# A change to a kernel

A Trainium2 kernel in Tile for eight cores. Each change is traced through the code before it is run; then its result is given, and at the end why.

## The inputs

From the reference program:

~~~python
kernel_name = 'mk_xattn_ffn_d1_seqx_r8_16c7c4'
~~~

The reference program's inputs, by name, type and shape, before any split over the cores:

~~~text
x: bfloat16 [4, 256, 256]
ctx_1024: bfloat16 [4, 256, 128]
L0_xattn_in_proj_w: bfloat16 [256, 128]
L0_xattn_conv_w: bfloat16 [256, 1, 4]
L0_xattn_conv_b: bfloat16 [256]
L0_xattn_x_proj_w: bfloat16 [40, 256]
L0_xattn_dt_proj_w: bfloat16 [256, 8]
L0_xattn_dt_proj_b: bfloat16 [256]
L0_xattn_A_log: bfloat16 [256, 16]
L0_xattn_D: bfloat16 [256]
L0_ffn_gate_w: bfloat16 [256, 16]
L0_ffn_expert_bias: bfloat16 [16]
L0_ffn_shared_gate_w: bfloat16 [256, 128]
L0_ffn_shared_up_w: bfloat16 [256, 128]
L0_ffn_shared_down_w: bfloat16 [128, 256]
L0_ffn_experts_gate_up: bfloat16 [16, 256, 256]
L0_ffn_experts_down: bfloat16 [16, 128, 256]
~~~

## The kernel

This version passes the check below.

~~~python
from concourse import bass, mybir
from concourse.libnrt import get_dma_mask_from_physical, PhysicalAddress, logical_to_physical_core_id
BF = mybir.dt.bfloat16
F32 = mybir.dt.float32
AF = mybir.ActivationFunctionType
OP = mybir.AluOpType
EN = mybir.EngineType
def input_shard_spec():
    b = ("core_a", "core_b")
    return {
        "x": (b, "hbm", None),
        "ctx_1024": (b, None, None),
        "L0_xattn_dt_proj_w": ("hbm", None),
        "L0_xattn_dt_proj_b": ("hbm",),
        "L0_xattn_A_log": ("hbm", None),
        "L0_xattn_D": ("hbm",),
    }
def _phys(rank_on_chip, arm):
    first = arm.logical - arm.logical % 8
    return logical_to_physical_core_id(first + rank_on_chip, arm.node_id_4 & 1, trn_type="TRN2")
def kernel(tc, ins, outs):
    nc = tc.nc
    out = outs[0]
    V, S, T, G = nc.vector, nc.scalar, nc.tensor, nc.gpsimd
    w = {k[3:]: v for k, v in ins.items() if k.startswith("L0_")}
    order = {EN.PE, EN.Activation, EN.DVE, EN.Pool, EN.SP}
    with (
        tc.sbuf_pool(name="sb", bufs=1) as P,
        tc.sbuf_pool(name="rot", bufs=3) as R,
        tc.psum_pool(name="psb", bufs=6) as PB,
        tc.psum_pool(name="psa", bufs=1) as PA,
        tc.manual_schedule(engines=order),
    ):
        def bank(shape, dtype=F32):
            return PB.tile(shape, dtype, name="bank", tag="b")
        idt = P.tile([128, 128], BF, name="idt")
        G.memset(idt[:], 1.0)
        G.affine_select(out=idt[:], in_=idt[:], compare_op=OP.is_equal, fill=0.0, base=0,
                        pattern=[[-1, 128]], channel_multiplier=1)
        X = P.tile([128, 2, 128], BF, name="X")
        GA = P.tile([128, 3, 256], BF, name="GA")
        GB = P.tile([128, 4, 256], BF, name="GB")
        junk = P.tile([128, 512], BF, name="junk")
        V.memset(junk[:], 0.0)
        V.memset(GA[:].bitcast(mybir.dt.uint32), 0)
        V.memset(GB[:].bitcast(mybir.dt.uint32), 0)
        xin = P.tile([128, 2, 260], BF, name="xin")
        V.memset(xin[:, :, 0:3], 0.0)
        dA = P.tile([128, 3, 2, 256], F32, name="dA")
        V.memset(dA[:, :, :, 0:1], 0.0)
        def dummy(n, width=512):
            t = bank([128, 512])
            for _ in range(n):
                T.matmul(t[:, 0:width], lhsT=junk[:, 0:128], rhs=junk[:, 0:width], start=True, stop=True)
        cw = P.tile([128, 2, 4], BF, name="cw")
        inp = P.tile([128, 2, 128], BF, name="inp")
        ctx = P.tile([128, 2, 128], BF, name="ctx")
        xp = P.tile([40, 256], BF, name="xp")
        x = P.tile([128, 256], BF, name="x")
        dtw = P.tile([128, 8], BF, name="dtw")
        cb = P.tile([128, 2], BF, name="cb")
        dtb = P.tile([128, 1], BF, name="dtb")
        alog = P.tile([16, 128], BF, name="alog")
        dsk = P.tile([128, 1], BF, name="dsk")
        gw = P.tile([128, 2, 16], BF, name="gw")
        eb = P.tile([128, 16], BF, name="eb")
        wgu = P.tile([128, 17, 2, 256], BF, name="wgu")
        wdn = P.tile([128, 17, 256], BF, name="wdn")
        nc.sync.dma_start(ctx[:], ins["ctx_1024"].rearrange("o (c p) m -> p (o c) m", p=128))
        S.dma_start(inp[:], w["xattn_in_proj_w"].rearrange("(c p) m -> p c m", p=128))
        S.preload_act_table_set("silu_and_others")
        nc.sync.dma_start(cw[:], w["xattn_conv_w"].rearrange("(c p) o k -> p c (o k)", p=128))
        nc.sync.dma_start(xp[:], w["xattn_x_proj_w"][:, :])
        nc.sync.dma_start(dtw[:], w["xattn_dt_proj_w"][:, :])
        nc.sync.dma_start(cb[:], w["xattn_conv_b"].rearrange("(c p) -> p c", p=128), allow_slow_non_contiguous=True)
        nc.sync.dma_start(x[:], ins["x"].rearrange("o p d -> p (o d)"))
        nc.sync.dma_start(dtb[:], w["xattn_dt_proj_b"].rearrange("(p o) -> p o", o=1))
        nc.sync.dma_start(alog[:], w["xattn_A_log"].rearrange("(g e) n -> g (e n)", e=8))
        nc.sync.dma_start(dsk[:], w["xattn_D"].rearrange("(p o) -> p o", o=1))
        nc.sync.dma_start(gw[:], w["ffn_gate_w"].rearrange("(c p) e -> p c e", p=128))
        nc.sync.dma_start(eb[:], w["ffn_expert_bias"][:].partition_broadcast(128))
        nc.sync.dma_start(wgu[:, 16, :, 0:128], w["ffn_shared_gate_w"].rearrange("(c p) j -> p c j", p=128))
        nc.sync.dma_start(wgu[:, 16, :, 128:256], w["ffn_shared_up_w"].rearrange("(c p) j -> p c j", p=128))
        for e in range(0, 16, 4):
            nc.sync.dma_start(wgu[:, e:e + 4], w["ffn_experts_gate_up"][e:e + 4].rearrange("e (c p) j -> p e c j", p=128))
        nc.sync.dma_start(wdn[:, 16], w["ffn_shared_down_w"][:, :])
        for e in range(0, 16, 8):
            nc.sync.dma_start(wdn[:, e:e + 8], w["ffn_experts_down"][e:e + 8].rearrange("e p d -> p e d"))
        with tc.collective(replica_groups=[list(range(8))], shared_outs=[X[:], GA[:], GB[:]], sems=3) as cc:
            s_x, s_a, s_b = cc.sems
            mh = P.tile([128, 1], F32, name="mh")
            G.memset(mh[:], -0.5)
            pid = V.partition_id()
            h = pid % 2
            dg = P.tile([128, 2, 4, 128], BF, name="dg")
            G.tensor_tensor(dg[:, 1], idt[:].unsqueeze(1).to_broadcast([128, 4, 128]),
                            cw[:, 1].unsqueeze(2).to_broadcast([128, 4, 128]), OP.mult)
            rep = P.tile([128, 16 * 8, 16], BF, name="rep")
            G.tensor_copy(rep[:], idt[:].unsqueeze(2).to_broadcast([128, 128, 16]))
            repf = rep[:].rearrange("p (g e) n -> p g (e n)", g=16)
            red = P.tile([128, 248], BF, name="red")
            G.memset(red[:], 1.0)
            G.affine_select(out=red[:], in_=red[:], compare_op=OP.is_ge, fill=0.0, base=16 * 120,
                            pattern=[[-16, 248]], channel_multiplier=1)
            G.affine_select(out=red[:], in_=red[:], compare_op=OP.is_ge, fill=0.0, base=-16 * 120 + 15,
                            pattern=[[16, 248]], channel_multiplier=-1)
            dD = P.tile([128, 128], BF, name="dD")
            G.tensor_tensor(dD[:], idt[:], dsk[:].to_broadcast([128, 128]), OP.mult)
            dummy(4)
            psc = bank([128, 256], BF)
            for j in range(2):
                T.transpose(psc[:, j * 128:(j + 1) * 128], ctx[:, j], idt[:])
            psi = bank([128, 256], BF)
            for j in range(2):
                T.transpose(psi[:, j * 128:(j + 1) * 128], inp[:, j], idt[:])
            cT = P.tile([128, 256], BF, name="cT")
            V.tensor_copy(cT[:], psc[:])
            iT = P.tile([128, 256], BF, name="iT")
            S.copy(iT[:], psi[:])
            cwf = P.tile([128, 4], F32, name="cwf")
            V.tensor_copy(cwf[:], cw[:, 0])
            for k in range(2):
                V.tensor_scalar(dg[:, 0, k], idt[:], cwf[:, k:k + 1], None, OP.mult)
            pxi = []
            for c in range(2):
                pxi.append(bank([128, 256]))
                T.matmul(pxi[c][:], lhsT=iT[:, c * 128:(c + 1) * 128], rhs=cT[:], start=True, stop=True)
            S.copy(xin[:, 0, 3:259], pxi[0][:])
            for k in range(2, 4):
                V.tensor_scalar(dg[:, 0, k], idt[:], cwf[:, k:k + 1], None, OP.mult)
            V.tensor_copy(xin[:, 1, 3:259], pxi[1][:])
            pst = bank([128, 2, 48], BF)
            psd = bank([8, 128], BF)
            psv = []
            for c in range(2):
                psv.append(bank([128, 256]))
                for k in range(4):
                    T.matmul(psv[c][:], lhsT=dg[:, c, k], rhs=xin[:, c, k:k + 256], start=(k == 0), stop=(k == 3))
                if c == 0:
                    T.transpose(psd[:], dtw[:], idt[:])
                    for j in range(2):
                        T.transpose(pst[:, j, 0:40], xp[:, j * 128:(j + 1) * 128], idt[0:40, 0:40])
            dtT = P.tile([8, 128], BF, name="dtT")
            V.tensor_copy(dtT[:], psd[:])
            pxd = bank([128, 2, 128])
            for c in range(2):
                T.matmul(pxd[:, c], lhsT=xp[0:8, c * 128:(c + 1) * 128], rhs=dtT[:], start=True, stop=True)
            xBC = P.tile([128, 2, 2, 8, 16], BF, name="xBC")
            for c in range(2):
                V.tensor_copy(xBC[:, c, 0], pst[:, c, 8:24].unsqueeze(1).to_broadcast([128, 8, 16]))
            xdt = P.tile([128, 2, 128], BF, name="xdt")
            V.tensor_copy(xdt[:], pxd[:])
            for c in range(2):
                V.tensor_copy(xBC[:, c, 1], pst[:, c, 24:40].unsqueeze(1).to_broadcast([128, 8, 16]))
            u = P.tile([128, 2, 256], BF, name="u")
            for c in range(2):
                S.activation(u[:, c], psv[c][:], AF.Silu, bias=cb[:, c:c + 1])
            S.preload_act_table_set("natural_log_exp_and_others")
            psl = bank([128, 16], BF)
            T.transpose(psl[:], alog[:], idt[0:16, 0:16])
            psdt = bank([128, 256])
            for c in range(2):
                T.matmul(psdt[:], lhsT=xdt[:, c], rhs=u[:, c], start=(c == 0), stop=(c == 1))
            psBC = [bank([128, 256]) for _ in range(2)]
            for i in range(2):
                for c in range(2):
                    T.matmul(psBC[i][:], lhsT=xBC[:, c, i].rearrange("p e n -> p (e n)"), rhs=u[:, c],
                             start=(c == 0), stop=(c == 1))
            al = P.tile([128, 16], F32, name="al")
            V.tensor_copy(al[:], psl[:])
            uo = u[:, bass.ds(h, 1)].rearrange("p o l -> p (o l)")
            uown = P.tile([128, 256], BF, name="uown")
            V.tensor_copy(uown[:], uo)
            mn = P.tile([128, 256], F32, name="mn")
            V.tensor_scalar(mn[:], psdt[:], dtb[:], 40.0, OP.add, OP.min)
            vb = P.tile([128, 256], BF, name="vb")
            V.tensor_scalar(vb[:], psdt[:], dtb[:], None, OP.add)
            BC = P.tile([128, 2, 256], BF, name="BC")
            V.tensor_copy(BC[:, 0], psBC[0][:])
            V.tensor_copy(BC[:, 1], psBC[1][:])
            S.activation(mn[:], mn[:], AF.Exp)
            ea = P.tile([128, 16], F32, name="ea")
            S.activation(ea[:], al[:], AF.Exp)
            lnb = P.tile([128, 256], BF, name="lnb")
            S.activation(lnb[:], mn[:], AF.Ln, bias=1.0)
            st = P.tile([128, 6], F32, name="st")
            V.bn_stats(st[:], x[:])
            nA = P.tile([128, 16], F32, name="nA")
            V.tensor_scalar(nA[:], ea[:], -1.0, None, OP.mult)
            dd = P.tile([128, 2, 256], BF, name="dd")
            V.tensor_tensor(dd[:, 0], vb[:], lnb[:], OP.max)
            V.tensor_tensor(dd[:, 1], dd[:, 0], uown[:], OP.mult)
            mv = P.tile([128, 2], F32, name="mv")
            V.bn_aggr(mv[:], st[:])
            Md = P.tile([128, 2, 128], BF, name="Md")
            G.memset(Md[:, 1], -1.0 / 256.0)
            G.tensor_scalar(Md[:, 0], idt[:], -1.0 / 256.0, None, OP.add)
            onb = P.tile([128, 128], BF, name="onb")
            G.memset(onb[:], 1.0)
            gwh = P.tile([128, 2, 16], BF, name="gwh")
            G.tensor_scalar(gwh[:], gw[:], 0.5, None, OP.mult)
            ebf = P.tile([128, 16], F32, name="ebf")
            G.tensor_copy(ebf[:], eb[:])
            py = PA.tile([128, 256], F32, name="py", tag="acc")
            prs, scs, bus, sts = {}, {}, {}, {}
            def both(i):
                return BC[:, i].unsqueeze(1).to_broadcast([128, 2, 256])
            def do_rep(q):
                prs[q] = [bank([128, 2, 256]) for _ in range(2)]
                for i in range(2) if q == 0 else (None,):
                    for j in range(2):
                        if i is None:
                            T.matmul(prs[q][j][:], lhsT=repf[:, 2 * q + j], rhs=dd[:], start=True, stop=True)
                        else:
                            T.matmul(prs[q][j][:, i], lhsT=repf[:, 2 * q + j], rhs=dd[:, i], start=True, stop=True)
            def do_dur(q):
                dur = R.tile([128, 2, 256], BF, name="dur")
                for j in range(2):
                    S.copy(dur[:, j], prs[q][j][:, 1])
                bus[q] = R.tile([128, 2, 256], BF, name="bu")
                G.tensor_tensor(bus[q][:], dur[:], both(0), OP.mult)
            def do_exp(q, js=(0, 1)):
                for j in js:
                    S.activation(dA[:, q % 3, j, 1:256], prs[q][j][:, 0, 1:256], AF.Exp,
                                 scale=nA[:, 2 * q + j:2 * q + j + 1])
            def do_scan(q):
                sts[q] = R.tile([128, 2, 256], BF, name="st_")
                V.tensor_tensor_scan(sts[q][:].rearrange("p j l -> p (j l)"),
                                     dA[:, q % 3].rearrange("p j l -> p (j l)"),
                                     bus[q][:].rearrange("p j l -> p (j l)"), 0.0, OP.mult, OP.add)
            def do_c(q):
                scs[q] = R.tile([128, 2, 256], BF, name="sc_")
                V.tensor_tensor(scs[q][:], sts[q][:], both(1), OP.mult)
            def do_red(q):
                for j in range(2):
                    g = 2 * q + j
                    T.matmul(py[:], lhsT=red[:, 120 - 8 * g:248 - 8 * g], rhs=scs[q][:, j], start=False, stop=(g == 15))
            do_rep(0)
            do_rep(1)
            do_exp(0, (0,))
            bus[0] = R.tile([128, 2, 256], BF, name="bu")
            bus[1] = R.tile([128, 2, 256], BF, name="bu")
            for j in range(2):
                V.tensor_tensor(bus[0][:, j], prs[0][j][:, 1], BC[:, 0], OP.mult)
            dur1 = R.tile([128, 2, 256], BF, name="dur")
            S.copy(dur1[:, 1], prs[1][1][:, 1])
            G.tensor_tensor(bus[1][:, 1], dur1[:, 1], BC[:, 0], OP.mult)
            V.tensor_tensor(bus[1][:, 0], prs[1][0][:, 1], BC[:, 0], OP.mult)
            do_exp(0, (1,))
            do_exp(1)
            T.matmul(py[:], lhsT=dD[:], rhs=uown[:], start=True, stop=False)
            do_rep(2)
            do_scan(0)
            psx = bank([128, 2, 128], BF)
            for c in range(2):
                T.transpose(psx[:, c], x[:, c * 128:(c + 1) * 128], idt[:])
            pcm = bank([128, 16])
            for c in range(2):
                T.matmul(pcm[:], lhsT=onb[:], rhs=gwh[:, c], start=(c == 0), stop=(c == 1))
            xT = P.tile([128, 2, 128], BF, name="xT")
            cm = P.tile([128, 16], F32, name="cm")
            zt = P.tile([128, 256], F32, name="zt")
            ze = P.tile([128, 256], F32, name="ze")
            sz = P.tile([128, 256], F32, name="sz")
            zr = P.tile([128, 4], F32, name="zr")
            for q in range(1, 8):
                if q + 1 < 8:
                    do_dur(q + 1)
                    do_exp(q + 1)
                if q + 2 < 8:
                    do_rep(q + 2)
                if q > 5:
                    dummy(2)
                do_scan(q)
                do_c(q - 1)
                do_red(q - 1)
                if q == 2:
                    S.copy(xT[:], psx[:])
                    S.copy(cm[:], pcm[:])
                    G.tensor_scalar(zr[:, 0:1], mv[:, 1:2], 1e-5, None, OP.add)
                    G.tensor_tensor(zr[:, 1:2], zr[:, 0:1], mh[:], OP.pow)
                    G.tensor_tensor(zr[:, 2:3], zr[:, 1:2], mv[:, 0:1], OP.mult)
                    G.tensor_scalar(zr[:, 3:4], zr[:, 1:2], -1.0, None, OP.mult)
                if q == 3:
                    G.tensor_scalar(zt[:], x[:], zr[:, 1:2], zr[:, 2:3], OP.mult, OP.subtract)
                if q == 6:
                    S.activation(ze[:], x[:], AF.Exp, scale=zr[:, 3:4], bias=zr[:, 2:3])
                    S.activation(ze[:], ze[:], AF.Ln, bias=1.0)
                    S.activation(ze[:], ze[:], AF.Exp, scale=-1.0)
                    S.preload_act_table_set("silu_and_others")
                    G.tensor_tensor(sz[:], zt[:], ze[:], OP.mult)
            dummy(1)
            do_c(7)
            do_red(7)
            snd = P.tile([128, 128], BF, name="snd")
            oth = bass.ds((1 - h) * 128, 128)
            own = bass.ds(h * 128, 128)
            V.tensor_tensor(snd[:], py[:, oth], sz[:, oth], OP.mult)
            V.tensor_tensor(X[:, bass.ds(h, 1)].rearrange("p o l -> p (o l)"), py[:, own], sz[:, own], OP.mult)
            for arm in tc.SwitchCoreId([EN.Pool], n=512):
                me = arm.pa
                hh = me.phys & 1
                to = PhysicalAddress.from_phys(me.phys ^ 1)
                cc.remote_dma(X[:, hh], snd[:], remote_sem=s_x, pid=to.pnc, routing_id=to.rid,
                              dma_engine_mask=get_dma_mask_from_physical(me.phys, to.phys))
            px = [bank([128, 128]) for _ in range(2)]
            for c in range(2):
                for k in range(2):
                    T.matmul(px[c][:], lhsT=Md[:, c ^ k], rhs=xT[:, k], start=(k == 0), stop=False)
            pl = bank([128, 16])
            for k in range(2):
                T.matmul(pl[:], lhsT=xT[:, k], rhs=gwh[:, k], start=(k == 0), stop=False)
            dummy(4)
            cc.wait_inc(s_x, 16, acquire=[X[:]])
            x1 = PA.tile([128, 256], F32, name="x1", tag="res")
            T.matmul(x1[:], lhsT=idt[:], rhs=x[:], start=True, stop=False)
            for c in range(2):
                for k in range(2):
                    T.matmul(px[c][:], lhsT=Md[:, c ^ k], rhs=X[:, k], start=False, stop=(k == 1))
            for c in range(2):
                T.matmul(x1[:, c * 128:(c + 1) * 128], lhsT=X[:, c], rhs=idt[:], start=False, stop=(c == 1))
            for k in range(2):
                T.matmul(pl[:], lhsT=X[:, k], rhs=gwh[:, k], start=False, stop=(k == 1))
            xb = P.tile([128, 2, 128], BF, name="xb")
            V.tensor_copy(xb[:, 0], px[0][:])
            S.copy(xb[:, 1], px[1][:])
            st2 = P.tile([128, 6], F32, name="st2")
            V.bn_stats(st2[:], x1[:])
            mv2 = P.tile([128, 2], F32, name="mv2")
            V.bn_aggr(mv2[:], st2[:])
            r = P.tile([128, 2], F32, name="r")
            G.tensor_scalar(r[:, 0:1], mv2[:, 1:2], 1e-5, None, OP.add)
            G.tensor_tensor(r[:, 1:2], r[:, 0:1], mh[:], OP.pow)
            rr = r[:, 1:2]
            nl = P.tile([128, 16], F32, name="nl")
            V.scalar_tensor_tensor(nl[:], cm[:], mv2[:, 0:1], pl[:], OP.mult, OP.subtract)
            sg = P.tile([128, 16], F32, name="sg")
            S.activation(sg[:], nl[:], AF.Tanh, scale=rr)
            V.tensor_scalar(sg[:], sg[:], -0.5, 0.5, OP.mult, OP.add)
            sel = P.tile([128, 16], F32, name="sel")
            V.tensor_tensor(sel[:], sg[:], ebf[:], OP.add)
            m8 = P.tile([128, 8], F32, name="m8")
            V.max(m8[:], sel[:])
            cbu = P.tile([128, 16], F32, name="cbu")
            cs = P.tile([128, 1], F32, name="cs")
            V.scalar_tensor_tensor(cbu[:], sel[:], m8[:, 1:2], sg[:], OP.is_ge, OP.mult, accum_out=cs[:])
            V.tensor_scalar(cs[:], cs[:], 1e-20, None, OP.add)
            V.reciprocal(cs[:], cs[:])
            cr = P.tile([128, 17], F32, name="cr")
            V.tensor_scalar(cr[:, 0:16], cbu[:], cs[:], rr, OP.mult, OP.mult)
            V.tensor_copy(cr[:, 16:17], rr)
            units = [[16, 0]] + [[e, e + 1] for e in range(1, 15, 2)] + [[15]]
            NU = len(units)
            pgs, hss, hts = {}, {}, {}
            def do_gu(i):
                es = units[i]
                n = len(es)
                pgs[i] = bank([128, 2, 256])
                step = es[1] - es[0] if n > 1 else 1
                if step == 1:
                    for c in range(2):
                        T.matmul(pgs[i][:, 0:n], lhsT=xb[:, c], rhs=wgu[:, es[0]:es[0] + n, c],
                                 start=(c == 0), stop=(c == 1))
                else:
                    for k, e in enumerate(es):
                        for c in range(2):
                            T.matmul(pgs[i][:, k], lhsT=xb[:, c], rhs=wgu[:, e, c], start=(c == 0), stop=(c == 1))
            def do_act(i):
                es = units[i]
                n = len(es)
                sl = R.tile([128, 2, 128], BF, name="sl")
                S.activation(sl[:, 0:n], pgs[i][:, 0:n, 0:128], AF.Silu, scale=rr)
                hs = hss[i] = R.tile([128, 2, 128], BF, name="hs")
                for k, e in enumerate(es):
                    V.scalar_tensor_tensor(hs[:, k], pgs[i][:, k, 128:256], cr[:, e:e + 1], sl[:, k], OP.mult, OP.mult)
            def do_tr(i):
                n = len(units[i])
                pt = bank([128, 2, 128], BF)
                for k in range(n):
                    T.transpose(pt[:, k], hss[i][:, k], idt[:])
                hts[i] = R.tile([128, 2, 128], BF, name="ht")
                if i == NU - 1:
                    V.tensor_copy(hts[i][:, 0:n], pt[:, 0:n])
                else:
                    S.copy(hts[i][:, 0:n], pt[:, 0:n])
            def do_down(i):
                for k, e in enumerate(units[i]):
                    T.matmul(po[:], lhsT=hts[i][:, k], rhs=wdn[:, e], start=(e == 16), stop=(e == 15))
            po = PA.tile([128, 256], F32, name="po", tag="acc")
            xs = P.tile([128, 256], F32, name="xs")
            ahead = 4
            for i in range(ahead):
                do_gu(i)
                do_act(i)
                if i == 1:
                    S.copy(xs[:], x1[:])
            for i in range(NU + 1):
                if i < NU:
                    do_tr(i)
                if i + ahead < NU:
                    do_gu(i + ahead)
                    do_act(i + ahead)
                if i >= 1:
                    do_down(i - 1)
            ob = P.tile([128, 256], BF, name="ob")
            V.tensor_tensor(ob[:], po[:], xs[:], OP.add)
            outv = out.rearrange("b (h p) d -> p (b h) d", p=128)
            for arm in tc.SwitchCoreId([EN.Pool], n=512):
                me, r_ = arm.pa, arm.logical % 8
                zero = _phys(0, arm)
                if r_:
                    to = PhysicalAddress.from_phys(zero)
                    cc.remote_dma(GA[:, r_ - 1] if r_ < 4 else GB[:, r_ - 4], ob[:],
                                  remote_sem=s_a if r_ < 4 else s_b, pid=to.pnc, routing_id=to.rid,
                                  dma_engine_mask=get_dma_mask_from_physical(me.phys, to.phys))
                else:
                    for rk, sem, buf in ((range(1, 4), s_a, GA), (range(4, 8), s_b, GB)):
                        total = sum(bin(get_dma_mask_from_physical(_phys(k, arm), me.phys)).count("1") for k in rk)
                        cc.wait_inc(sem, total, acquire=[buf[:]])
            S.dma_start(outv[:, 0], ob[:])
            S.dma_start(outv[:, 1:4], GA[:])
            nc.sync.dma_start(outv[:, 4:8], GB[:])
~~~

## The check

Each version is built for the chip and then run in the instruction-level simulator with its race detector on. The run must end, and the outputs must be finite and agree with the reference within bounds. A version can fail by a data race, a semaphore race, a deadlock, NaN or inf, wrong values, a read of memory that it has not written, or a refusal by the build. The simulator fills memory that was never written with NaN and refuses most reads of bytes that still belong to an earlier tile. Tile gives a tile its slot at its first write; tiles of one tag take their slots in the order in which the code first writes them, while other ready work may be reordered; a deadlock over slots is found when the kernel is built.

## Change 1, to the kernel above

~~~diff
--- before.py
+++ after.py
@@ -88,8 +88,6 @@
             nc.sync.dma_start(wdn[:, e:e + 8], w["ffn_experts_down"][e:e + 8].rearrange("e p d -> p e d"))
         with tc.collective(replica_groups=[list(range(8))], shared_outs=[X[:], GA[:], GB[:]], sems=3) as cc:
             s_x, s_a, s_b = cc.sems
-            mh = P.tile([128, 1], F32, name="mh")
-            G.memset(mh[:], -0.5)
             pid = V.partition_id()
             h = pid % 2
             dg = P.tile([128, 2, 4, 128], BF, name="dg")
@@ -107,9 +105,11 @@
             dD = P.tile([128, 128], BF, name="dD")
             G.tensor_tensor(dD[:], idt[:], dsk[:].to_broadcast([128, 128]), OP.mult)
             dummy(4)
+            dummy(1, 128)
             psc = bank([128, 256], BF)
             for j in range(2):
                 T.transpose(psc[:, j * 128:(j + 1) * 128], ctx[:, j], idt[:])
+            dummy(1, 256)
             psi = bank([128, 256], BF)
             for j in range(2):
                 T.transpose(psi[:, j * 128:(j + 1) * 128], inp[:, j], idt[:])
@@ -121,6 +121,8 @@
             V.tensor_copy(cwf[:], cw[:, 0])
             for k in range(2):
                 V.tensor_scalar(dg[:, 0, k], idt[:], cwf[:, k:k + 1], None, OP.mult)
+            dummy(1)
+            dummy(1, 128)
             pxi = []
             for c in range(2):
                 pxi.append(bank([128, 256]))
@@ -131,20 +133,20 @@
             V.tensor_copy(xin[:, 1, 3:259], pxi[1][:])
             pst = bank([128, 2, 48], BF)
             psd = bank([8, 128], BF)
+            T.transpose(psd[:], dtw[:], idt[:])
+            for j in range(2):
+                T.transpose(pst[:, j, 0:40], xp[:, j * 128:(j + 1) * 128], idt[0:40, 0:40])
             psv = []
             for c in range(2):
                 psv.append(bank([128, 256]))
                 for k in range(4):
                     T.matmul(psv[c][:], lhsT=dg[:, c, k], rhs=xin[:, c, k:k + 256], start=(k == 0), stop=(k == 3))
                 if c == 0:
-                    T.transpose(psd[:], dtw[:], idt[:])
+                    dtT = P.tile([8, 128], BF, name="dtT")
+                    V.tensor_copy(dtT[:], psd[:])
+                    pxd = bank([128, 2, 128])
                     for j in range(2):
-                        T.transpose(pst[:, j, 0:40], xp[:, j * 128:(j + 1) * 128], idt[0:40, 0:40])
-            dtT = P.tile([8, 128], BF, name="dtT")
-            V.tensor_copy(dtT[:], psd[:])
-            pxd = bank([128, 2, 128])
-            for c in range(2):
-                T.matmul(pxd[:, c], lhsT=xp[0:8, c * 128:(c + 1) * 128], rhs=dtT[:], start=True, stop=True)
+                        T.matmul(pxd[:, j], lhsT=xp[0:8, j * 128:(j + 1) * 128], rhs=dtT[:], start=True, stop=True)
             xBC = P.tile([128, 2, 2, 8, 16], BF, name="xBC")
             for c in range(2):
                 V.tensor_copy(xBC[:, c, 0], pst[:, c, 8:24].unsqueeze(1).to_broadcast([128, 8, 16]))
@@ -152,6 +154,14 @@
             V.tensor_copy(xdt[:], pxd[:])
             for c in range(2):
                 V.tensor_copy(xBC[:, c, 1], pst[:, c, 24:40].unsqueeze(1).to_broadcast([128, 8, 16]))
+            st = P.tile([128, 6], F32, name="st")
+            V.bn_stats(st[:], x[:])
+            mv = P.tile([128, 2], F32, name="mv")
+            V.bn_aggr(mv[:], st[:])
+            zr = P.tile([128, 4], F32, name="zr")
+            G.tensor_scalar(zr[:, 1:2], mv[:, 1:2], 1e-5, -0.5, OP.add, OP.pow)
+            G.tensor_tensor(zr[:, 2:3], zr[:, 1:2], mv[:, 0:1], OP.mult)
+            G.tensor_scalar(zr[:, 3:4], zr[:, 1:2], -1.0, None, OP.mult)
             u = P.tile([128, 2, 256], BF, name="u")
             for c in range(2):
                 S.activation(u[:, c], psv[c][:], AF.Silu, bias=cb[:, c:c + 1])
@@ -183,15 +193,11 @@
             S.activation(ea[:], al[:], AF.Exp)
             lnb = P.tile([128, 256], BF, name="lnb")
             S.activation(lnb[:], mn[:], AF.Ln, bias=1.0)
-            st = P.tile([128, 6], F32, name="st")
-            V.bn_stats(st[:], x[:])
             nA = P.tile([128, 16], F32, name="nA")
             V.tensor_scalar(nA[:], ea[:], -1.0, None, OP.mult)
             dd = P.tile([128, 2, 256], BF, name="dd")
             V.tensor_tensor(dd[:, 0], vb[:], lnb[:], OP.max)
             V.tensor_tensor(dd[:, 1], dd[:, 0], uown[:], OP.mult)
-            mv = P.tile([128, 2], F32, name="mv")
-            V.bn_aggr(mv[:], st[:])
             Md = P.tile([128, 2, 128], BF, name="Md")
             G.memset(Md[:, 1], -1.0 / 256.0)
             G.tensor_scalar(Md[:, 0], idt[:], -1.0 / 256.0, None, OP.add)
@@ -262,7 +268,6 @@
             zt = P.tile([128, 256], F32, name="zt")
             ze = P.tile([128, 256], F32, name="ze")
             sz = P.tile([128, 256], F32, name="sz")
-            zr = P.tile([128, 4], F32, name="zr")
             for q in range(1, 8):
                 if q + 1 < 8:
                     do_dur(q + 1)
@@ -277,19 +282,13 @@
                 if q == 2:
                     S.copy(xT[:], psx[:])
                     S.copy(cm[:], pcm[:])
-                    G.tensor_scalar(zr[:, 0:1], mv[:, 1:2], 1e-5, None, OP.add)
-                    G.tensor_tensor(zr[:, 1:2], zr[:, 0:1], mh[:], OP.pow)
-                    G.tensor_tensor(zr[:, 2:3], zr[:, 1:2], mv[:, 0:1], OP.mult)
-                    G.tensor_scalar(zr[:, 3:4], zr[:, 1:2], -1.0, None, OP.mult)
-                if q == 3:
+                if q == 6:
                     G.tensor_scalar(zt[:], x[:], zr[:, 1:2], zr[:, 2:3], OP.mult, OP.subtract)
-                if q == 6:
                     S.activation(ze[:], x[:], AF.Exp, scale=zr[:, 3:4], bias=zr[:, 2:3])
                     S.activation(ze[:], ze[:], AF.Ln, bias=1.0)
                     S.activation(ze[:], ze[:], AF.Exp, scale=-1.0)
                     S.preload_act_table_set("silu_and_others")
                     G.tensor_tensor(sz[:], zt[:], ze[:], OP.mult)
-            dummy(1)
             do_c(7)
             do_red(7)
             snd = P.tile([128, 128], BF, name="snd")
@@ -310,7 +309,7 @@
             pl = bank([128, 16])
             for k in range(2):
                 T.matmul(pl[:], lhsT=xT[:, k], rhs=gwh[:, k], start=(k == 0), stop=False)
-            dummy(4)
+            dummy(3)
             cc.wait_inc(s_x, 16, acquire=[X[:]])
             x1 = PA.tile([128, 256], F32, name="x1", tag="res")
             T.matmul(x1[:], lhsT=idt[:], rhs=x[:], start=True, stop=False)
@@ -329,55 +328,43 @@
             mv2 = P.tile([128, 2], F32, name="mv2")
             V.bn_aggr(mv2[:], st2[:])
             r = P.tile([128, 2], F32, name="r")
-            G.tensor_scalar(r[:, 0:1], mv2[:, 1:2], 1e-5, None, OP.add)
-            G.tensor_tensor(r[:, 1:2], r[:, 0:1], mh[:], OP.pow)
+            G.tensor_scalar(r[:, 1:2], mv2[:, 1:2], 1e-5, -0.5, OP.add, OP.pow)
             rr = r[:, 1:2]
             nl = P.tile([128, 16], F32, name="nl")
             V.scalar_tensor_tensor(nl[:], cm[:], mv2[:, 0:1], pl[:], OP.mult, OP.subtract)
             sg = P.tile([128, 16], F32, name="sg")
             S.activation(sg[:], nl[:], AF.Tanh, scale=rr)
-            V.tensor_scalar(sg[:], sg[:], -0.5, 0.5, OP.mult, OP.add)
             sel = P.tile([128, 16], F32, name="sel")
-            V.tensor_tensor(sel[:], sg[:], ebf[:], OP.add)
             m8 = P.tile([128, 8], F32, name="m8")
-            V.max(m8[:], sel[:])
             cbu = P.tile([128, 16], F32, name="cbu")
             cs = P.tile([128, 1], F32, name="cs")
-            V.scalar_tensor_tensor(cbu[:], sel[:], m8[:, 1:2], sg[:], OP.is_ge, OP.mult, accum_out=cs[:])
-            V.tensor_scalar(cs[:], cs[:], 1e-20, None, OP.add)
-            V.reciprocal(cs[:], cs[:])
-            cr = P.tile([128, 17], F32, name="cr")
-            V.tensor_scalar(cr[:, 0:16], cbu[:], cs[:], rr, OP.mult, OP.mult)
-            V.tensor_copy(cr[:, 16:17], rr)
-            units = [[16, 0]] + [[e, e + 1] for e in range(1, 15, 2)] + [[15]]
+            cr = P.tile([128, 16], F32, name="cr")
+            dgc = P.tile([128, 17, 128], BF, name="dgc")
+            po = PA.tile([128, 256], F32, name="po", tag="acc")
+            xs = P.tile([128, 256], F32, name="xs")
+            units = [[16]] + [[e, e + 1] for e in range(0, 14, 2)] + [[14], [15]]
             NU = len(units)
-            pgs, hss, hts = {}, {}, {}
+            pgs, sls, hss, hts = {}, {}, {}, {}
             def do_gu(i):
                 es = units[i]
                 n = len(es)
                 pgs[i] = bank([128, 2, 256])
-                step = es[1] - es[0] if n > 1 else 1
-                if step == 1:
-                    for c in range(2):
-                        T.matmul(pgs[i][:, 0:n], lhsT=xb[:, c], rhs=wgu[:, es[0]:es[0] + n, c],
-                                 start=(c == 0), stop=(c == 1))
-                else:
-                    for k, e in enumerate(es):
-                        for c in range(2):
-                            T.matmul(pgs[i][:, k], lhsT=xb[:, c], rhs=wgu[:, e, c], start=(c == 0), stop=(c == 1))
-            def do_act(i):
-                es = units[i]
-                n = len(es)
-                sl = R.tile([128, 2, 128], BF, name="sl")
-                S.activation(sl[:, 0:n], pgs[i][:, 0:n, 0:128], AF.Silu, scale=rr)
-                hs = hss[i] = R.tile([128, 2, 128], BF, name="hs")
-                for k, e in enumerate(es):
-                    V.scalar_tensor_tensor(hs[:, k], pgs[i][:, k, 128:256], cr[:, e:e + 1], sl[:, k], OP.mult, OP.mult)
+                for c in range(2):
+                    T.matmul(pgs[i][:, 0:n], lhsT=xb[:, c], rhs=wgu[:, es[0]:es[0] + n, c],
+                             start=(c == 0), stop=(c == 1))
+            def do_silu(i):
+                n = len(units[i])
+                sls[i] = R.tile([128, 2, 128], BF, name="sl", bufs=5)
+                S.activation(sls[i][:, 0:n], pgs[i][:, 0:n, 0:128], AF.Silu, scale=rr)
+            def do_mul(i):
+                n = len(units[i])
+                hss[i] = R.tile([128, 2, 128], BF, name="hs", bufs=5)
+                V.tensor_tensor(hss[i][:, 0:n], pgs[i][:, 0:n, 128:256], sls[i][:, 0:n], OP.mult)
             def do_tr(i):
                 n = len(units[i])
-                pt = bank([128, 2, 128], BF)
-                for k in range(n):
-                    T.transpose(pt[:, k], hss[i][:, k], idt[:])
+                pt = bank([128, 2, 128])
+                for k, e in enumerate(units[i]):
+                    T.matmul(pt[:, k], lhsT=hss[i][:, k], rhs=dgc[:, e], start=True, stop=True)
                 hts[i] = R.tile([128, 2, 128], BF, name="ht")
                 if i == NU - 1:
                     V.tensor_copy(hts[i][:, 0:n], pt[:, 0:n])
@@ -386,20 +373,36 @@
             def do_down(i):
                 for k, e in enumerate(units[i]):
                     T.matmul(po[:], lhsT=hts[i][:, k], rhs=wdn[:, e], start=(e == 16), stop=(e == 15))
-            po = PA.tile([128, 256], F32, name="po", tag="acc")
-            xs = P.tile([128, 256], F32, name="xs")
             ahead = 4
             for i in range(ahead):
                 do_gu(i)
-                do_act(i)
-                if i == 1:
-                    S.copy(xs[:], x1[:])
+                do_silu(i)
+            V.tensor_scalar(sg[:], sg[:], -0.5, 0.5, OP.mult, OP.add)
+            V.tensor_tensor(sel[:], sg[:], ebf[:], OP.add)
+            V.tensor_scalar(dgc[:, 16], idt[:], rr, None, OP.mult)
+            V.max(m8[:], sel[:])
+            do_mul(0)
+            V.scalar_tensor_tensor(cbu[:], sel[:], m8[:, 1:2], sg[:], OP.is_ge, OP.mult, accum_out=cs[:])
+            V.tensor_scalar(cs[:], cs[:], 1e-20, None, OP.add)
+            V.reciprocal(cs[:], cs[:])
+            do_mul(1)
+            V.tensor_scalar(cr[:], cbu[:], cs[:], rr, OP.mult, OP.mult)
+            for e in range(4, 16, 2):
+                G.tensor_tensor(dgc[:, e:e + 2], idt[:].unsqueeze(1).to_broadcast([128, 2, 128]),
+                                cr[:, e:e + 2].unsqueeze(2).to_broadcast([128, 2, 128]), OP.mult)
+            for e in range(4):
+                V.tensor_scalar(dgc[:, e], idt[:], cr[:, e:e + 1], None, OP.mult)
+                if e & 1:
+                    do_mul(2 + e // 2)
             for i in range(NU + 1):
                 if i < NU:
                     do_tr(i)
+                if i == 0:
+                    S.copy(xs[:], x1[:])
                 if i + ahead < NU:
                     do_gu(i + ahead)
-                    do_act(i + ahead)
+                    do_silu(i + ahead)
+                    do_mul(i + ahead)
                 if i >= 1:
                     do_down(i - 1)
             ob = P.tile([128, 256], BF, name="ob")
~~~

### Trace

1. Hunks in order.
 - `mh` and its memset go.
 - Dummies are added: `dummy(1, 128)`, `dummy(1, 256)`, `dummy(1)`, `dummy(1, 128)`, each a tile of tag "b" (six slots).
 - The `psd`/`pst` transposes move before `psv`; `dtT` and `pxd` move into the `c == 0` branch.
 - `st`, `mv`, `zr` move up to before `u`; `zr` uses add then pow with -0.5.
 - `zt` moves to q == 6; one `dummy(1)` goes; `dummy(4)` becomes `dummy(3)`.
 - `r` uses the same fused form; the selection arithmetic moves after the first four gate/up units.
 - `cr` shrinks to 16 columns; `dgc` [128,17,128] BF is new; `units` is regrouped; `do_act` splits into `do_silu` and `do_mul` with `bufs=5`; `do_tr` becomes a matmul by a diagonal; `po`, `xs` are declared earlier.

2. Does any name lose its writer? `mh` was read only in the two pow lines, and both are replaced. `zr[:, 0:1]` and `r[:, 0:1]` are no longer written; readers use only `zr[:, 1:2]`, `2:3`, `3:4` and `rr = r[:, 1:2]`. All of these are written. `cr[:, 16:17]` is gone, and its sole role is now `V.tensor_scalar(dgc[:, 16], idt[:], rr, ...)`.

3. Is the fused pow legal and equal? `G.tensor_scalar(zr[:, 1:2], mv[:, 1:2], 1e-5, -0.5, OP.add, OP.pow)` is (var + 1e-5)^-0.5, the value formerly made in two instructions. Operands are fp32 in SBUF, so Pool touches no PSUM. Two-op tensor_scalar on G already exists with `OP.mult, OP.subtract`, and pow on G exists as a tensor_tensor. The Trainium skill does not say whether Pool takes pow with an immediate; this stays a small residual.

4. Early banks in order of first write: dummy4(1), dummy(2), psc(3), dummy(4), psi(5), dummy(6), dummy(7), pxi0(8), pxi1(9), psd(10), pst(11), psv0(12), pxd(13), psv1(14), psl(15), psdt(16), psBC0(17), psBC1(18). Taken as a strict rotation by six, each would need the tile six before it.
 - pxi1(9) needs psc freed by the `cT` copy, which it reads anyway. pst(11) needs psi freed by `iT`, already needed by pxi.
 - pxd(13) and psv0(12) need dummies, which have no readers.
 - psv1(14) needs pxi0 freed by S into `xin[:, 0]`, needed earlier by psv0.
 - psl needs pxi1 freed by the `xin[:, 1]` copy, which psv1 reads.
 - psdt needs psd freed by `dtT`; psBC0 needs pst freed by the `xBC` copies; psBC1 needs psv0 freed by `u[:, 0]`.

5. Could PE and Vector block each other at pxd? PE order is psd, pst, psv0, pxd, psv1. `pxd` needs `dtT`; Vector reaches `dtT` after cT, cwf, dg, `xin[:, 1]`, and these need only psc and pxi1. Vector then does `xBC[:, c, 0]` (pst, already written), `xdt` (pxd), then the second `xBC`. No earlier PE instruction waits on a later Vector one.

6. Moved statistics: `V.bn_stats(st[:], x[:])` needs the load of `x`, which waits on nothing here. G's `zr` lines follow `dD` and precede `Md`; they wait on `bn_aggr` only. `u` then uses psv and `cb`. No circular wait. `zt` at q == 6 precedes `sz`, its only reader, on G.

7. Main loop banks: do_rep order is unchanged. `psx` and `pcm` are freed by S at q == 2; do_rep(5) at q = 3 may want those slots and comes later on PE. Dropping `dummy(1)` only shifts the rotation. At the end the order is px0, px1, pl, dummy, with open groups px0, px1, pl in three separate banks. The dummy uses start=True in its own bank, and `x1` lies under tag "res". The PSUM page of the Trainium skill warns that a `first_mm` clears the bits of the whole bank; no other group shares these banks.

8. FFN indices: units are [16], [0,1] … [12,13], [14], [15]; NU = 1 + 7 + 2 = 10. do_gu(1): rhs `wgu[:, 0:2, c]` is 2×256 = 512 columns, exactly one bank of fp32. do_gu(0), (8) and (9) use n = 1. Each `po` group starts at e = 16, unit 0, the first do_down, and stops at e = 15, the last.

9. Does the diagonal matmul keep the math? `hss[i][:, k]` is [token, j]; `dgc[:, e]` is diag over tokens; lhsT.T @ rhs gives [j, token] scaled by cr of the token. That is the earlier transpose of the scaled product. `pt` is fp32, [128,2,128] = 1 KiB. The second start=True clears bits, not data, and each matmul is a complete group, so column block 0 survives. Rounding adds one bf16 step for `cr`.

10. Is every `dgc[:, e]` written first? e = 16 by V; 4–15 by G in pairs 4, 6, …, 14; 0–3 by V. All precede do_tr(0) in the code. `cr` is written before both users; `sg`, `sel`, `m8`, `cbu`, `cs` run in their former order. G mixes bf16 `idt` with fp32 `cr`, both SBUF.

11. Slots and queues in the tail. Banks: px0, px1, pl, dummy, g0, g1, g2, g3, pt0, g4, pt1, g5, pt2, g6, pt3, g7. Taken as a strict rotation, g2 would need px0 (freed by `xb`), g3 px1, pt0 pl (freed by `nl`), g4 the dummy, pt1 g0 (do_mul(0)), g5 g1, pt2 g2, g6 g3 (do_mul(3)), pt3 pt0 (S copy), g7 g4 (do_mul(4)).
 - do_mul(4) needs silu(4), which on S follows the ht copy of pt0 and `xs`. pt0 needs hs0 and dgc[16], both earlier. No cycle.
 - `hs` with five slots: do_mul(5) at i = 1 needs hs0, read by do_tr(0). do_mul(9) at i = 5 needs hs4, read by do_tr(4). `sl`: silu(5) needs do_mul(0).
 - `ht` with three: ht3 needs do_down(0), issued at i = 1. The last, ht9, is copied by V after do_mul(9), needing do_down(6) at i = 7.

12. `po` shares "acc" with `py`; its first write, do_down(0), follows the `snd` and X reads, which feed xb. `x1` is kept until `S.copy(xs[:], x1[:])` at i = 0, with no later "res" tile. do_mul reads one PSUM and one SBUF operand, as Vector allows, and depends on silu of the same bank, so S and V do not meet there.

13. Semaphores are untouched: `cc.wait_inc(s_x, 16, ...)` and the gather stay as they were. Growth is 4352 B for `dgc` plus 2 KiB for `sl` and `hs`, small.

14. Weighing: no fault was found. The riskiest new access is the read of `dgc[:, e]` by do_tr, closed by the three sets of writes covering 0–16 before the loop. The remaining doubt is pow with an immediate on Pool. The forecast is a pass.

Verdict before the run: it passes the check (chance of passing: 87 in 100).

### Result

The version was refused by the build.

~~~text
AssertionError: tensor_scalar on nc.gpsimd: op0=add and op1=pow must each be one of bypass, add, subtract, mult, max, min, is_equal, is_gt, is_ge, is_le, is_lt, the Pool engine's TENSOR_SCALAR op set (neuron-cc: NCC_IXCG966 "Instruction engine check failed (Pool)"; a bit-vector op pair is a Vector-engine-only form there, NCC_IBIR766). not_equal and the bit-vector ops run on nc.vector.tensor_scalar; divide, pow, mod and abs_max on neither engine's tensor_scalar
~~~

## Trying a fix

The build refuses a `tensor_scalar` on `nc.gpsimd` whose pair is `op0=add`, `op1=pow`; the message puts pow on neither engine's `tensor_scalar`. Step 3 left this pair as a doubt and called the form legal by the example of mult with subtract, both of which are in the listed set. Change 1 wrote the pair twice: for `zr[:, 1:2]` from `mv[:, 1:2]`, which the code reaches first, and for `r[:, 1:2]` from `mv2[:, 1:2]`. It also removed `mh`. The repair must raise (var + 1e-5) to -0.5 without a pow in `tensor_scalar`. The passing kernel did it on Pool with an add into column 0 and a `tensor_tensor` pow by `mh`. Moving the pair to Vector would be refused too, so both fused lines are split and `mh` returns.

~~~diff
--- before.py
+++ after.py
@@ -89,4 +89,6 @@
         with tc.collective(replica_groups=[list(range(8))], shared_outs=[X[:], GA[:], GB[:]], sems=3) as cc:
             s_x, s_a, s_b = cc.sems
+            mh = P.tile([128, 1], F32, name="mh")
+            G.memset(mh[:], -0.5)
             pid = V.partition_id()
             h = pid % 2
@@ -160,5 +162,6 @@
             V.bn_aggr(mv[:], st[:])
             zr = P.tile([128, 4], F32, name="zr")
-            G.tensor_scalar(zr[:, 1:2], mv[:, 1:2], 1e-5, -0.5, OP.add, OP.pow)
+            G.tensor_scalar(zr[:, 0:1], mv[:, 1:2], 1e-5, None, OP.add)
+            G.tensor_tensor(zr[:, 1:2], zr[:, 0:1], mh[:], OP.pow)
             G.tensor_tensor(zr[:, 2:3], zr[:, 1:2], mv[:, 0:1], OP.mult)
             G.tensor_scalar(zr[:, 3:4], zr[:, 1:2], -1.0, None, OP.mult)
@@ -329,5 +332,6 @@
             V.bn_aggr(mv2[:], st2[:])
             r = P.tile([128, 2], F32, name="r")
-            G.tensor_scalar(r[:, 1:2], mv2[:, 1:2], 1e-5, -0.5, OP.add, OP.pow)
+            G.tensor_scalar(r[:, 0:1], mv2[:, 1:2], 1e-5, None, OP.add)
+            G.tensor_tensor(r[:, 1:2], r[:, 0:1], mh[:], OP.pow)
             rr = r[:, 1:2]
             nl = P.tile([128, 16], F32, name="nl")
~~~

Both pow pairs are gone, and the add and the `tensor_tensor` pow are forms that the passing kernel already built. `mh` is written before either reader, and `zr` and `r` already have a column 0. The added space is one fp32 value per partition, with no new bank or slot. What weighs against a pass is a fault hidden behind the refusal, in the `bufs=5` tiles or in the `dgc` products of bf16 and fp32 operands. Chance of passing: 88 in 100.

The patched version passed the check.

The run confirms the repair for the check: the build takes both places in their split form and the values agree, though the patched version was not run on a chip. The patch cures the fault. It gives up only the fused form of the two lines and keeps the rest of the change, the earlier place of `zr` included. The forecast's "no new bank or slot" holds for PSUM and the rotating tags; `mh` takes its own place in pool `P`.

## Why change 1 failed

The deciding rule is the message's: on `nc.gpsimd`, both ops of a `tensor_scalar` must belong to that instruction form's own set, and pow does not. Before the change the lines were protected because the add stood alone in a `tensor_scalar`, and the power ran as a Pool `tensor_tensor` against a tile filled with -0.5, a form that the build takes.

On a chip. The build refuses this version, so no program exists and nothing reaches a chip.

The trace in hindsight. Step 3 went wrong. It asked whether Pool takes pow with an immediate, found no rule, and still let it pass as "a small residual". Its support was `OP.mult, OP.subtract` in a `tensor_scalar` and pow in a `tensor_tensor`; neither shows pow legal in a `tensor_scalar`. The kernel before the change gave a hint: it kept a [128, 1] tile `mh` and a second Pool instruction in both places, although the Pool `tensor_scalar` that writes `zt` carries two ops. That suggests an avoided form without proving it.

Step 14 named this doubt as the remaining one, yet the forecast stayed at 87.

Step 9 counted too few roundings, with no part in the refusal: besides `cr`, the copy of the fp32 `pt` into the bf16 `ht` now rounds, where the old bf16 `pt` made that copy exact. The patched version keeps these roundings, and its values stayed within the bounds.

Step 11's conclusion of no cycle and step 13 hold. No second fault showed once the pow lines were split.

To carry over. When a change merges two instructions into one two-op `tensor_scalar`, check each op against the set that this instruction form takes on that engine; pow being accepted in Pool's `tensor_tensor` does not make it legal in its `tensor_scalar`.
